# A change to a kernel

A Trainium2 kernel in raw Bass. Each change is traced through the code before it is run; then its result is given, and at the end why.

## The inputs

The reference program's inputs, by name, type and shape:

~~~text
x: float32 [32, 256, 256]
ctx_1024: float32 [32, 256, 256]
g_xattn: float32 [1]
g_ffn: float32 [1]
L0_xattn_Wq: float32 [256, 1024]
L0_xattn_Wkv: float32 [256, 2048]
L0_xattn_Wout: float32 [1024, 256]
L0_xattn_bout: float32 [256]
L0_ffn_ln1_g: float32 [256]
L0_ffn_ln1_b: float32 [256]
L0_ffn_w1: float32 [1024, 256]
L0_ffn_b1: float32 [1024]
L0_ffn_ln2_g: float32 [1024]
L0_ffn_ln2_b: float32 [1024]
L0_ffn_w2: float32 [256, 1024]
L0_ffn_b2: float32 [256]
~~~

## The kernel

This version passes the check below. Parts that the changes do not touch are left out, as marked.

~~~python
from contextlib import ExitStack
import concourse.bass as bass
from concourse import mybir
F32 = mybir.dt.float32
BF16 = mybir.dt.bfloat16
F16 = mybir.dt.float16
ALU = mybir.AluOpType
ACT = mybir.ActivationFunctionType
AX = mybir.AxisListType
P = 128
D = 256
H = 1024
KD = D // P
KH = H // P
T = 4
TOKENS = 32 * 256
S = TOKENS // (P * T)
LN_EPS = 1e-5
QEPS = 1e-5
QMAX = 127.0
ROUND = 1.5 * 2.0 ** 23
TINY = 2.0 ** -24
NPART = 3
NPROD = NPART * NPART
VEC = 4 * H // P
KINDS = 6
ROWS = 64
SETS = 6
def wait(engine, sem, value):
    if value > 0:
        engine.wait_ge(sem, value)
def live(k):
    return 0 <= k < S
def block_kernel(nc, x, ctx_in, g_x, g_f, Wkv, Wout, bout, ln1_g, ln1_b, w1, b1, ln2_g, ln2_b, w2, b2,
# ... lines 35 to 40 left out
    with stack:
        def sb(name, shape, dt=F32):
            return stack.enter_context(nc.sbuf_tensor(name, shape, dt))
        def sem(name):
            return stack.enter_context(nc.semaphore(name))
# ... lines 46 to 53 left out
        w2T = sb("w2T", [P, KH, D], F16)
# ... lines 55 to 58 left out
        deq = sb("deq", [P, 2])
        deq_inv = sb("deq_inv", [P, 2])
# ... lines 61 to 67 left out
        b2_rows = sb("b2_rows", [P, 2 * D], BF16)
        b1_rows = sb("b1_rows", [P, 2, H], BF16)
# ... lines 70 to 73 left out
        x1 = sb("x1", [P, SETS, T, D])
        res = sb("res", [P, 2, T, D])
        h1 = sb("h1", [P, T, D])
# ... lines 77 to 79 left out
        junk = sb("junk", [P, 2, H], BF16)
        y = sb("y", [P, 2, T, H])
        q2 = sb("q2", [P, T, H], F16)
        q2T = sb("q2T", [P, T, KH, P], F16)
        bn = sb("bn", [P, T, 6])
        gap1 = sb("gap1", [P, T])
        mean1 = sb("mean1", [P, T])
        usum = sb("usum", [P, T])
# ... lines 88 to 107 stand in the diff
        wv_raw, wout_raw = lend(u, 0, KD), lend(u, 1, KH)
        w1_raw, w2_raw = lend(y[:, 1, :, :], 0, KH), lend(y[:, 1, :, :], 1, KD)
        wvT = lend(y[:, 0, :, :], 0, KH)
        slot_a, slot_b, slot_c = [stack.enter_context(nc.psum_tensor(n, [P, 1024], F32))
                                  for n in ("slot_a", "slot_b", "slot_c")]
        bank_q = stack.enter_context(nc.psum_tensor("bank_q", [P, 512], F32))
        bank_f = stack.enter_context(nc.psum_tensor("bank_f", [P, 512], F32))
        parts_q = parts[:, :, 0:KINDS * NPROD].rearrange("p t (q j) -> p t q j", q=KINDS)
        stat_t = stat[:, :, :].rearrange("p q t -> p t q")
        wv_in, wout_in, w1_in, w2_in = sem("wv_in"), sem("wout_in"), sem("w1_in"), sem("w2_in")
        gates_in, vec_in = sem("gates_in"), sem("vec_in")
        g1_in, g2_in = sem("g1_in"), sem("g2_in")
        parts_out, rows_in, bout_in = sem("parts_out"), sem("rows_in"), sem("bout_in")
        consts, rows_zero, vec_zero = sem("consts"), sem("rows_zero"), sem("vec_zero")
        wv_turned, wv_copied = sem("wv_turned"), sem("wv_copied")
        wvo_done, wvo_copied = sem("wvo_done"), sem("wvo_copied")
        tanh_done = sem("tanh_done")
        prep = sem("prep")
        vec_split = sem("vec_split")
        wabs_done, wsum_done = sem("wabs_done"), sem("wsum_done")
        wscaled = sem("wscaled")
        wround_steps, wround_done = sem("wround_steps"), sem("wround_done")
        wT_done, wT_copied = sem("wT_done"), sem("wT_copied")
        x_loaded = [sem("x_loaded0"), sem("x_loaded1")]
        c_loaded = [sem("c_loaded0"), sem("c_loaded1")]
        stored = [sem("stored0"), sem("stored1")]
        q1T_in = sem("q1T_in")
        q2T_in = [sem(f"q2T_in{t}") for t in range(T)]
        ctxT_done, ctxT_copied = sem("ctxT_done"), sem("ctxT_copied")
        attn_done, x1_done = sem("attn_done"), sem("x1_done")
        bn_done, join_steps, var1_done = sem("bn_done"), sem("join_steps"), sem("var1_done")
        var2_done, rstd_done, std_done = sem("var2_done"), sem("rstd_done"), sem("std_done")
# ... lines 140 to 159 stand in the diff
        block = stack.enter_context(nc.Block())
        @block.sync
        def _(sp):
# ... lines 163 to 165 left out
            def load_x(k):
                wait(sp, x1_done, 2 * (k - 1))
                sp.dma_start(x_in[:, k % 2, :], x_v[k]).then_inc(x_loaded[k % 2], 16)
            def turn_first(k):
                wait(sp, q1_done, k + 1)
                wait(sp, hid_done, T * k)
                sp.dma_start_transpose(q1T[:, :, :], q1[:, :, :].rearrange("p t d -> p (t d)")) \
                    .then_inc(q1T_in, 16)
            def turn_second(k, t):
                wait(sp, q2_done, T * k + t + 1)
                wait(sp, ffn_done, T * (k - 1) + t + 1)
                sp.dma_start_transpose(q2T[:, t, :, :], q2[:, t, :]).then_inc(q2T_in[t], 16)
            def store(k, h):
                cols = slice(h * T * D // 2, (h + 1) * T * D // 2)
                wait(sp, final_done, T * k + 2 * h + 2)
# ... lines 181 to 228 left out
            sp.wait_ge(stored[0], 16 * S)
            sp.wait_ge(stored[1], 16 * S)
        @block.gpsimd
        def _(pool):
            nc.gpsimd.memset(vec[:, :], 0.0).then_inc(vec_zero, 1)
            nc.gpsimd.memset(ident_f[:, :], 0.0).then_inc(consts, 1)
            nc.gpsimd.memset(ones_f[:, :], 1.0).then_inc(consts, 1)
            pool.wait_ge(consts, 2)
            nc.gpsimd.affine_select(out=ident_f[:, :], in_=ident_f[:, :], compare_op=ALU.not_equal,
                                    fill=1.0, base=0, pattern=[[-1, P]], channel_multiplier=1) \
                .then_inc(consts, 1)
            pool.wait_ge(consts, 3)
            nc.gpsimd.tensor_copy(ident_b[:, :], ident_f[:, :]).then_inc(consts, 1)
            nc.gpsimd.memset(ones_b[:, :], 1.0).then_inc(consts, 1)
            nc.gpsimd.memset(bout_rows[:, :], 0.0).then_inc(rows_zero, 1)
            nc.gpsimd.memset(half_neg[:, :, :], -0.5).then_inc(consts, 1)
# ... lines 245 to 261 stand in the diff
                def gain_first(k):
                    wait(pool, x1_done, 2 * k + 2)
                    wait(pool, q1_done, k)
                    nc.gpsimd.tensor_tensor(
                        h1[:, :, :], x1[:, k % SETS, :, :],
                        g1_bc[:, :].unsqueeze(1).to_broadcast([P, T, D]), ALU.mult) \
                        .then_inc(gain1_done, 1)
                def gain(k, t):
                    wait(pool, q2_done, T * (k - 2) + t + 1)
# ... lines 271 to 278 stand in the diff
                        two = slice(2 * h, 2 * h + 2)
                        pool.wait_ge(x1_done, h + 1)
                        op = nc.gpsimd.tensor_tensor(
                            h1[:, two, :], x1[:, 0, two, :],
                            g1_bc[:, :].unsqueeze(1).to_broadcast([P, 2, D]), ALU.mult)
                    op.then_inc(gain1_done, 1)
# ... lines 285 to 300 stand in the diff
                body(i)
        @block.scalar
        def _(act):
            act.wait_ge(vec_zero, 1)
            at = 0
            for v in (b1, ln2_g, ln2_b, bout, ln1_g, ln1_b, b2):
                act.dma_start(vec[at:at + v.shape[0] // VEC, :],
                              v.rearrange("(p n) -> p n", n=VEC)).then_inc(vec_in, 16)
                at += v.shape[0] // VEC
            act.dma_start(tg[:, 0:1], g_x.rearrange("(a n) -> a n", a=1).to_broadcast([P, 1])) \
                .then_inc(gates_in, 16)
            act.dma_start(tg[:, 1:2], g_f.rearrange("(a n) -> a n", a=1).to_broadcast([P, 1])) \
                .then_inc(gates_in, 16)
            for n, slot in enumerate((slot_a, slot_b)):
                act.wait_ge(wv_turned, n + 1)
                nc.scalar.copy(wvT[:, 4 * n:4 * n + 4, :].rearrange("p k d -> p (k d)"), slot[:, :]) \
                    .then_inc(wv_copied, 1)
# ... lines 318 to 324 stand in the diff
                half = slice(512 * h, 512 * (h + 1))
                wait(act, ctxT_done, 2 * k + h + 1)
                wait(act, attn_done, 2 * (k - 1) + h + 1)
                nc.scalar.copy(ctxT[:, half], bank_q[:, :]).then_inc(ctxT_copied, 1)
            take_context(0, 0)
            take_context(0, 1)
            act.wait_ge(wvo_done, 1)
            nc.scalar.copy(wvo[:, :, :].rearrange("p k d -> p (k d)"), slot_c[:, 0:KD * D]) \
                .then_inc(wvo_copied, 1)
            def weight_copy(w, n):
                dst = w1T[:, n, :] if w == 0 else \
                    w2T[:, 4 * n:4 * n + 4, :].rearrange("p k d -> p (k d)")
                act.wait_ge(wT_done, 2 * w + n + 1)
                nc.scalar.activation(dst, (slot_a, slot_b)[n][:, :], ACT.Copy, bias=-ROUND) \
                    .then_inc(wT_copied, 1)
# ... lines 340 to 363 stand in the diff
                    wait(act, gain2_done, T * (i - 1) + t + 1)
# ... lines 365 to 371 stand in the diff
                    wait(act, square_done, T * i + t - 1)
                    nc.scalar.activation(junk[:, t % 2, :], u[:, t, :], ACT.Square, scale=-float(H),
                                         bias=usum[:, t:t + 1], accum_out=usq[:, t:t + 1]) \
                        .then_inc(square_done, 1)
# ... lines 376 to 392 left out
                if i == 0:
                    take_context(2, 0)
                    take_rows()
# ... lines 396 to 409 stand in the diff
                if live(i + 3) and i > 0:
                    take_context(i + 3, 0)
                if live(i):
                    gelu(1)
                    square(1)
                    gelu(2)
# ... lines 416 to 426 stand in the diff
        def _(dve):
            dve.wait_ge(vec_in, 16 * 7)
            nc.vector.tensor_copy(vec_parts[:, 0, :], vec[:, :]).then_inc(prep, 1)
            dve.wait_ge(prep, 1)
            nc.vector.tensor_tensor(vec_rest[:, :], vec[:, :], vec_parts[:, 0, :], ALU.subtract) \
# ... lines 432 to 435 left out
            nc.vector.tensor_tensor(vec_rest[:, :], vec_rest[:, :], vec_parts[:, 1, :],
                                    ALU.subtract).then_inc(prep, 1)
# ... lines 438 to 441 left out
            def sum_weights(w):
                dve.wait_ge((w1_in, w2_in)[w], 16)
                nc.vector.tensor_reduce(wsum[:, w:w + 1], raw(w), AX.X, ALU.add,
                                        apply_absolute_value=True).then_inc(wabs_done, 1)
            def scale_weights(w):
                one = slice(w, w + 1)
                base = 4 + 2 * w
# ... lines 449 to 451 left out
                dve.wait_ge(prep, base + 1)
                nc.vector.reciprocal(wscale[:, one], wmean[:, one]).then_inc(prep, 1)
                dve.wait_ge(prep, base + 2)
# ... lines 455 to 460 left out
                nc.vector.tensor_scalar(deq_inv[:, one], wscale[:, one], QMAX * TINY, None, ALU.mult) \
                    .then_inc(wscaled, 1)
            def round_weights(w, n):
                if n == 0:
                    dve.wait_ge(prep, 6 + 2 * w)
                    nc.vector.tensor_scalar(raw(w), raw(w), wscale[:, w:w + 1], ROUND, ALU.mult,
                                            ALU.add).then_inc(wround_steps, 1)
                else:
                    dve.wait_ge(wround_steps, w + 1)
# ... lines 470 to 502 stand in the diff
                        wait(dve, x_loaded[k % 2], 16 * (k // 2 + 1))
                    nc.vector.scalar_tensor_tensor(
                        out=x1[:, k % SETS, 2 * h:2 * h + 2, :].rearrange("p t d -> p (t d)"),
                        in0=attention_bank(k, h), scalar=tg[:, 0:1],
                        in1=x_in[:, k % 2, 512 * h:512 * (h + 1)], op0=ALU.mult, op1=ALU.add) \
                        .then_inc(x1_done, 1)
                def statistics(k, t):
                    if t % 2 == 0:
                        wait(dve, x1_done, 2 * k + t // 2 + 1)
                        wait(dve, join_steps, 3 * k)
# ... lines 513 to 515 left out
                def join(k, n):
                    if n == 0:
                        wait(dve, bn_done, k + 1)
                        wait(dve, std_done, i + 2)
                        wait(dve, split_steps, split_count(i))
                        nc.vector.tensor_tensor(mean1[:, :], bn[:, :, 1], bn[:, :, 4], ALU.add)
                        nc.vector.tensor_tensor(gap1[:, :], bn[:, :, 1], bn[:, :, 4], ALU.subtract)
                        nc.vector.tensor_tensor(var[:, 0, :], bn[:, :, 2], bn[:, :, 5], ALU.add) \
                            .then_inc(join_steps, 1)
                    elif n == 1:
                        wait(dve, join_steps, 3 * k + 1)
                        nc.vector.tensor_scalar(stat[:, 0, :], mean1[:, :], -0.5, None, ALU.mult)
                        nc.vector.tensor_tensor(gap1[:, :], gap1[:, :], gap1[:, :], ALU.mult) \
                            .then_inc(join_steps, 1)
                    elif n == 2:
                        wait(dve, join_steps, 3 * k + 2)
                        nc.vector.scalar_tensor_tensor(
                            out=var[:, 0, :], in0=gap1[:, :], scalar=D / 4.0, in1=var[:, 0, :],
                            op0=ALU.mult, op1=ALU.add).then_inc(join_steps, 1)
                    else:
                        wait(dve, join_steps, 3 * k + 3)
                        nc.vector.tensor_scalar(var[:, 0, :], var[:, 0, :], (1.0 + LN_EPS) / D,
                                                LN_EPS * LN_EPS, ALU.mult, ALU.add) \
                            .then_inc(var1_done, 1)
                def shift_first(k):
                    wait(dve, gain1_done, k + 1)
                    wait(dve, shift1_done, k + 1)
# ... lines 543 to 577 stand in the diff
                    wait(dve, gain2_done, T * k + t + 1)
# ... lines 579 to 620 stand in the diff
                    if t == 0:
# ... lines 622 to 628 stand in the diff
                    scale_weights(0)
                    round_weights(0, 0)
# ... lines 631 to 634 left out
                if i == -2:
# ... lines 636 to 642 left out
                        join(0, n)
                    scale_weights(1)
# ... lines 645 to 660 stand in the diff
                    for n in range(4):
# ... lines 662 to 673 stand in the diff
                    residual(2, 1)
                    statistics(2, 2)
# ... lines 676 to 748 stand in the diff
                    for k in range(KD):
                        turned = nc.tensor.transpose(
                            slot[:, m * D + k * P:m * D + (k + 1) * P],
                            wv_raw[:, k, (4 * n + m) * P:(4 * n + m + 1) * P], ident_f[:, :])
                turned.then_inc(wv_turned, 1)
# ... lines 754 to 760 stand in the diff
                    c = h * T * KD // 2 + b
                    turned = nc.tensor.transpose(bank_q[:, b * P:(b + 1) * P],
                                                 c_in[:, k % 2, c * P:(c + 1) * P],
                                                 ident_f[:, :])
                turned.then_inc(ctxT_done, 1)
            turn_context(0, 0)
# ... lines 767 to 778 left out
            def turn_weights(w, n):
# ... lines 780 to 782 left out
                slot = (slot_a, slot_b)[n]
# ... lines 784 to 789 left out
            turn_context(0, 1)
            sum_weights(0)
            combine(1).then_inc(wvo_done, 1)
            def body(i):
                def attention(k, h):
# ... lines 795 to 801 stand in the diff
                        acc = attention_bank(k, h)[:, (t % 2) * D:(t % 2 + 1) * D]
                        nc.tensor.matmul(acc, ones_b[:, :], bout_rows[:, :], start=True, stop=False)
                        for j in range(KD):
                            b = t * KD + j
                            product = nc.tensor.matmul(acc, ctxT[:, b * P:(b + 1) * P], wvo[:, j, :],
                                                       start=False, stop=(j == KD - 1))
                    product.then_inc(attn_done, 1)
                def turn_rows():
                    wait(pe, split_steps, split_count(i))
                    wait(pe, h1_done, min(i + 1, S))
                    wait(pe, y_done, T * (i - 1))
                    for a in range(2):
                        turned = nc.tensor.transpose(
                            slot_c[:, a * P // 2:(a + 1) * P // 2].bitcast(BF16),
                            parts[:, 2 * a:2 * a + 2, :].rearrange("p t r -> p (t r)"),
                            ident_b[:, :])
                    turned.then_inc(rows_done, 1)
                def correction(k, t):
# ... lines 820 to 826 stand in the diff
                def shift_first(k):
# ... lines 828 to 834 stand in the diff
                    slot = (slot_a, slot_b)[t % 2]
# ... lines 836 to 863 stand in the diff
                    attention(0, 0)
                    attention(0, 1)
                    sum_weights(1)
                    return
                if i == -2:
                    turn_context(1, 0)
# ... lines 870 to 873 left out
                if i == -1:
# ... lines 875 to 878 left out
                    pe.wait_ge(wscaled, 2)
# ... lines 880 to 885 left out
                if i == 0:
                    turn_rows()
                    pe.wait_ge(wT_copied, 4)
                    hidden(0)
                    shift_first(1)
                    hidden(1)
                    attention(2, 0)
                    attention(2, 1)
                    hidden(2)
                    turn_context(3, 0)
# ... lines 896 to 910 stand in the diff
                    correction(i - 1, 1)
                if live(i):
                    hidden(1)
                if live(i - 1):
# ... lines 915 to 934 stand in the diff
        'L0_ffn_ln1_g', 'L0_ffn_ln1_b', 'L0_ffn_w1', 'L0_ffn_b1', 'L0_ffn_ln2_g', 'L0_ffn_ln2_b',
        'L0_ffn_w2', 'L0_ffn_b2']
def kernel(**inputs):
# ... lines 938 to 948 left out
    shape = inputs['x'].shape
# ... lines 950 to 953 left out
~~~

## The check

Each version is built for the chip and then run in the instruction-level simulator with its race detector on. The run must end, and the outputs must be finite and agree with the reference within bounds. A version can fail by a data race, a semaphore race, a deadlock, NaN or inf, wrong values, a read of memory that it has not written, or a refusal by the build. The simulator fills memory that was never written with NaN and refuses most reads of bytes that still belong to an earlier tile.

## Change 1, to the kernel above

~~~diff
--- before.py
+++ after.py
@@ -88,20 +88,15 @@
         usq = sb("usq", [P, T])
         var = sb("var", [P, 2, T])
         rstd = sb("rstd", [P, 2, 2, T])
-        amax1 = sb("amax1", [P, T])
-        amax1_g = sb("amax1_g", [P, T])
-        amax1_inv = sb("amax1_inv", [P, T])
-        s1 = sb("s1", [P, T])
-        d1 = sb("d1", [P, 2, T])
-        amax2 = sb("amax2", [P, T])
-        amax2_g = sb("amax2_g", [P, T])
-        amax2_inv = sb("amax2_inv", [P, T])
-        s2 = sb("s2", [P, T])
-        d2 = sb("d2", [P, 2, T])
+        amax = sb("amax", [P, 2, T])
+        amax_g = sb("amax_g", [P, 2, T])
+        amax_inv = sb("amax_inv", [P, 2, T])
+        scale = sb("scale", [P, 2, T])
+        d12 = sb("d12", [P, 2, 2, T])
         stat = sb("stat", [P, KINDS, T])
         rest = sb("rest", [P, T, KINDS])
         parts = sb("parts", [P, T, ROWS], BF16)
-        rows = sb("rows", [P, 2, P], BF16)
+        rows = sb("rows", [P, 2, 2, P], BF16)
         def lend(buffer, half, blocks):
             return buffer[:, 2 * half:2 * half + 2, :].rearrange("p t n -> p (t n)") \
                 .rearrange("p (k n) -> p k n", k=blocks)
@@ -140,20 +135,22 @@
         split_steps = sem("split_steps")
         rows_done, rows_copied = sem("rows_done"), sem("rows_copied")
         gain1_done, shift1_done, h1_done = sem("gain1_done"), sem("shift1_done"), sem("h1_done")
-        first_steps, first_ready = sem("first_steps"), sem("first_ready")
+        amax1_done = sem("amax1_done")
+        scale_steps, scales_ready = sem("scale_steps"), sem("scales_ready")
         q1_done = sem("q1_done")
         hid_done, gelu_done, square_done = sem("hid_done"), sem("gelu_done"), sem("square_done")
         gain2_done, corr_done, y_done = sem("gain2_done"), sem("corr_done"), sem("y_done")
         amax2_done = sem("amax2_done")
-        second_steps, second_ready = sem("second_steps"), sem("second_ready")
         q2_done = sem("q2_done")
         ffn_done, final_done = sem("ffn_done"), sem("final_done")
         def attention_bank(k, h):
-            if h == 1 and k < 3:
+            if h == 0:
+                return bank_q[:, :]
+            if k < 3:
                 return slot_c[:, 512:1024] if k == 0 else bank_f[:, :]
-            return bank_q[:, :]
-        def second_count(k, pair):
-            return k + 1 if k < S - 1 else k + 1 + pair
+            return slot_b[:, 0:512]
+        def scales_after(i):
+            return i + 2 if i < S else S + 3
         bodies = range(-3, S + 2)
         def split_count(i):
             return 5 * (i + 2)
@@ -245,17 +242,18 @@
             nc.gpsimd.memset(parts[:, :, :], 0.0).then_inc(consts, 1)
             nc.gpsimd.memset(stat[:, :, :], 0.0).then_inc(consts, 1)
             nc.gpsimd.memset(var[:, :, :], 1.0).then_inc(consts, 1)
+            nc.gpsimd.memset(amax[:, :, :], 1.0).then_inc(consts, 1)
             nc.gpsimd.memset(ln1_rows[:, :].bitcast(F32), 0.0).then_inc(rows_zero, 1)
             nc.gpsimd.memset(b2_rows[:, :].bitcast(F32), 0.0).then_inc(rows_zero, 1)
             nc.gpsimd.memset(b1_rows[:, :, :].bitcast(F32), 0.0).then_inc(rows_zero, 1)
             nc.gpsimd.memset(ln2_rows[:, :, :].bitcast(F32), 0.0).then_inc(rows_zero, 1)
-            pool.wait_ge(consts, 9)
+            pool.wait_ge(consts, 10)
             def body(i):
                 def root(j):
                     wait(pool, var1_done, min(j + 2, S))
                     wait(pool, var2_done, j)
-                    wait(pool, first_ready, min(j, S))
-                    wait(pool, second_ready, j - 2)
+                    wait(pool, std_done, j + 1)
+                    wait(pool, scales_ready, scales_after(j - 2))
                     nc.gpsimd.tensor_tensor(rstd[:, j % 2, :, :], var[:, :, :], half_neg[:, :, :],
                                             ALU.pow) \
                         .then_inc(rstd_done, 1)
@@ -271,8 +269,42 @@
                     wait(pool, gelu_done, T * k + t + 1)
                     nc.gpsimd.tensor_tensor(y[:, k % 2, t, :], u[:, t, :], g2_bc[:, :],
                                             ALU.mult).then_inc(gain2_done, 1)
+                def variance(k):
+                    wait(pool, square_done, T * k + T)
+                    wait(pool, std_done, i + 2)
+                    wait(pool, split_steps, split_count(i))
+                    nc.gpsimd.tensor_scalar(stat[:, 2, :], usum[:, :], -1.0 / H, None, ALU.mult)
+                    nc.gpsimd.tensor_scalar(var[:, 1, :], usq[:, :], 1.0 / float(H) ** 3, LN_EPS,
+                                            ALU.mult, ALU.add).then_inc(var2_done, 1)
+                def deviations():
+                    wait(pool, rstd_done, i + 2)
+                    wait(pool, split_steps, split_count(i - 1))
+                    nc.gpsimd.tensor_tensor(stat[:, 1:4:2, :], var[:, :, :], rstd[:, i % 2, :, :],
+                                            ALU.mult).then_inc(std_done, 1)
+                def split(n):
+                    shape = [P, T, KINDS, NPART]
+                    if n == 0:
+                        wait(pool, std_done, min(i + 2, S + 2))
+                        wait(pool, join_steps, 3 * min(i + 2, S))
+                        wait(pool, scales_ready, scales_after(i - 1))
+                        wait(pool, rows_done, i + 1)
+                    else:
+                        wait(pool, split_steps, split_count(i - 1) + n)
+                    if n % 2 == 0:
+                        value = (stat_t, rest[:, :, :], rest[:, :, :])[n // 2]
+                        op = nc.gpsimd.tensor_copy(
+                            parts_q[:, :, :, 3 * (n // 2):3 * (n // 2) + 3],
+                            value.unsqueeze(3).to_broadcast(shape))
+                    else:
+                        value = (stat_t, rest[:, :, :])[n // 2]
+                        op = nc.gpsimd.tensor_tensor(rest[:, :, :], value,
+                                                     parts_q[:, :, :, 3 * (n // 2)], ALU.subtract)
+                    op.then_inc(split_steps, 1)
                 if -1 <= i <= S:
-                    wait(pool, split_steps, split_count(i))
+                    deviations()
+                if -1 <= i <= S + 1:
+                    for n in range(5):
+                        split(n)
                 if i == -2:
                     pool.wait_ge(g1_in, 16)
                     for h in range(2):
@@ -285,16 +317,14 @@
                 if i == 0:
                     pool.wait_ge(g2_in, 16)
                 if live(i - 1):
-                    if i > 1:
-                        gain(i - 1, 2)
                     gain(i - 1, 3)
                 if live(i + 1) and i > -1:
                     gain_first(i + 1)
                 if live(i):
                     gain(i, 0)
                     gain(i, 1)
-                if i == 0:
-                    gain(0, 2)
+                    gain(i, 2)
+                    variance(i)
                 if -1 <= i + 1 <= S:
                     root(i + 1)
             for i in bodies:
@@ -318,7 +348,7 @@
             act.wait_ge(vec_split, 1)
             act.dma_start(parts_dram[:, :].rearrange("j (p n) -> p j n", p=P), vec_parts[:, :, :]) \
                 .then_inc(parts_out, 16)
-            act.wait_ge(consts, 9)
+            act.wait_ge(consts, 10)
             act.wait_ge(gates_in, 32)
             nc.scalar.activation(tg[:, :], tg[:, :], ACT.Tanh).then_inc(tanh_done, 1)
             def take_context(k, h):
@@ -340,24 +370,24 @@
             def body(i):
                 def quantise_first(k, t):
                     if t == 0:
-                        wait(act, first_ready, k + 1)
+                        wait(act, scales_ready, scales_after(k - 1))
                         wait(act, q1T_in, 16 * k)
                     op = nc.scalar.activation(q1[:, t, :], h1[:, t, :], ACT.Copy,
-                                              scale=s1[:, t:t + 1])
+                                              scale=scale[:, 0, t:t + 1])
                     if t == T - 1:
                         op.then_inc(q1_done, 1)
                 def quantise(k, t):
-                    wait(act, second_ready, second_count(k, t // 2))
+                    wait(act, scales_ready, k + 3 + (t // 2 if k == S - 1 else 0))
                     wait(act, q2T_in[t], 16 * k)
                     nc.scalar.activation(q2[:, t, :], y[:, k % 2, t, :], ACT.Copy,
-                                         scale=s2[:, t:t + 1]).then_inc(q2_done, 1)
+                                         scale=scale[:, 1, t:t + 1]).then_inc(q2_done, 1)
                 def take_rows():
                     wait(act, rows_done, i + 2)
-                    wait(act, shift1_done, min(i + 1, S))
-                    wait(act, corr_done, T * (i - 1))
-                    wait(act, hid_done, T * min(i, S))
-                    wait(act, ffn_done, T * (i - 2))
-                    nc.scalar.copy(rows[:, :, :].rearrange("p a n -> p (a n)"),
+                    wait(act, shift1_done, i)
+                    wait(act, corr_done, T * (i - 2))
+                    wait(act, hid_done, T * (i - 1))
+                    wait(act, ffn_done, T * (i - 3))
+                    nc.scalar.copy(rows[:, i % 2, :, :].rearrange("p a n -> p (a n)"),
                                    slot_c[:, 0:P].bitcast(BF16)).then_inc(rows_copied, 1)
                 def gelu(t):
                     wait(act, hid_done, T * i + t + 1)
@@ -365,7 +395,7 @@
                     if t == 0:
                         wait(act, var2_done, i)
                     nc.scalar.activation(u[:, t, :], (slot_a, slot_b)[t % 2][:, :], ACT.Gelu,
-                                         scale=d1[:, i % 2, t:t + 1], accum_out=usum[:, t:t + 1]) \
+                                         scale=d12[:, (i - 1) % 2, 0, t:t + 1], accum_out=usum[:, t:t + 1]) \
                         .then_inc(gelu_done, 1)
                 def square(t):
                     wait(act, gelu_done, T * i + t + 1)
@@ -396,14 +426,16 @@
                     take_context(2, 1)
                 if live(i - 2):
                     quantise(i - 2, 0)
+                    if i == S + 1:
+                        quantise(i - 2, 1)
+                        quantise(i - 2, 2)
+                        quantise(i - 2, 3)
+                if i > 0:
+                    take_rows()
+                if live(i - 2) and i <= S:
                     quantise(i - 2, 1)
-                if 0 < i <= S:
-                    take_rows()
-                if live(i - 2):
                     quantise(i - 2, 2)
                     quantise(i - 2, 3)
-                if i == S + 1:
-                    take_rows()
                 if live(i):
                     gelu(0)
                     square(0)
@@ -416,11 +448,13 @@
                     square(2)
                 if i == 0:
                     take_context(3, 0)
+                if live(i + 3) and i > 0:
+                    take_context(i + 3, 1)
                 if live(i):
                     gelu(3)
                     square(3)
-                if live(i + 3) and i > -3:
-                    take_context(i + 3, 1)
+                if i == 0:
+                    take_context(3, 1)
             for i in bodies:
                 body(i)
         @block.vector
@@ -470,33 +504,6 @@
                     nc.vector.tensor_scalar(raw(w), raw(w), ROUND + 1.0, ROUND - 1.0, ALU.min,
                                             ALU.max).then_inc(wround_done, 1)
             def body(i):
-                def deviations():
-                    wait(dve, rstd_done, i + 2)
-                    wait(dve, split_steps, split_count(i - 1))
-                    nc.vector.tensor_tensor(stat[:, 1:4:2, :], var[:, :, :], rstd[:, i % 2, :, :],
-                                            ALU.mult) \
-                        .then_inc(std_done, 1)
-                def split(n):
-                    shape = [P, T, KINDS, NPART]
-                    if n == 0:
-                        wait(dve, std_done, min(i + 2, S + 2))
-                        wait(dve, join_steps, 3 * min(i + 2, S))
-                        wait(dve, first_ready, min(i + 1, S))
-                        wait(dve, second_ready, second_count(i - 2, 1))
-                        wait(dve, var2_done, min(i, S))
-                        wait(dve, rows_done, i + 1)
-                    else:
-                        wait(dve, split_steps, split_count(i - 1) + n)
-                    if n % 2 == 0:
-                        value = (stat_t, rest[:, :, :], rest[:, :, :])[n // 2]
-                        op = nc.vector.tensor_copy(
-                            parts_q[:, :, :, 3 * (n // 2):3 * (n // 2) + 3],
-                            value.unsqueeze(3).to_broadcast(shape))
-                    else:
-                        value = (stat_t, rest[:, :, :])[n // 2]
-                        op = nc.vector.tensor_tensor(rest[:, :, :], value,
-                                                     parts_q[:, :, :, 3 * (n // 2)], ALU.subtract)
-                    op.then_inc(split_steps, 1)
                 def residual(k, h):
                     wait(dve, attn_done, 2 * k + h + 1)
                     if h == 0:
@@ -543,35 +550,10 @@
                     nc.vector.tensor_tensor(h1[:, :, :].rearrange("p t d -> p (t d)"),
                                             h1[:, :, :].rearrange("p t d -> p (t d)"),
                                             slot_c[:, :], ALU.add).then_inc(h1_done, 1)
-                def first(k, n):
-                    if n == 0:
-                        wait(dve, h1_done, k + 1)
-                        nc.vector.tensor_reduce(amax1[:, :], h1[:, :, :], AX.X, ALU.max,
-                                                apply_absolute_value=True).then_inc(first_steps, 1)
-                    elif n == 1:
-                        wait(dve, first_steps, 4 * k + 1)
-                        nc.vector.tensor_tensor(amax1_g[:, :], amax1[:, :], rstd[:, i % 2, 0, :],
-                                                ALU.mult).then_inc(first_steps, 1)
-                    elif n == 2:
-                        wait(dve, first_steps, 4 * k + 2)
-                        nc.vector.tensor_scalar(amax1_g[:, :], amax1_g[:, :], QEPS, None, ALU.max) \
-                            .then_inc(first_steps, 1)
-                    elif n == 3:
-                        wait(dve, first_steps, 4 * k + 3)
-                        nc.vector.reciprocal(amax1_inv[:, :], amax1_g[:, :]).then_inc(first_steps, 1)
-                    else:
-                        wait(dve, first_steps, 4 * k + 4)
-                        wait(dve, gelu_done, T * (k - 1))
-                        wait(dve, q1_done, k)
-                        if k == 0:
-                            dve.wait_ge(wscaled, 1)
-                        nc.vector.tensor_scalar(stat[:, 4, :], amax1_inv[:, :], deq_inv[:, 0:1], None,
-                                                ALU.mult)
-                        nc.vector.tensor_scalar(d1[:, k % 2, :], amax1_g[:, :], deq[:, 0:1], None,
-                                                ALU.mult)
-                        nc.vector.scalar_tensor_tensor(
-                            out=s1[:, :], in0=amax1_inv[:, :], scalar=QMAX * TINY,
-                            in1=rstd[:, i % 2, 0, :], op0=ALU.mult, op1=ALU.mult).then_inc(first_ready, 1)
+                def first_max(k):
+                    wait(dve, h1_done, k + 1)
+                    nc.vector.tensor_reduce(amax[:, 0, :], h1[:, :, :], AX.X, ALU.max,
+                                            apply_absolute_value=True).then_inc(amax1_done, 1)
                 def row(k, t):
                     line = y[:, k % 2, t, :]
                     wait(dve, corr_done, T * k + t + 1)
@@ -579,42 +561,38 @@
                     nc.vector.tensor_tensor(line, line, slot_c[:, :], ALU.add).then_inc(y_done, 1)
                 def row_max(k, t):
                     wait(dve, y_done, T * k + t + 1)
-                    nc.vector.tensor_reduce(amax2[:, t:t + 1], y[:, k % 2, t, :], AX.X, ALU.max,
+                    nc.vector.tensor_reduce(amax[:, 1, t:t + 1], y[:, k % 2, t, :], AX.X, ALU.max,
                                             apply_absolute_value=True).then_inc(amax2_done, 1)
-                def second(k, n, those=slice(0, T)):
-                    base = 4 * (k + those.start // 2)
-                    if n == 0:
-                        wait(dve, amax2_done, T * k + those.stop)
-                        nc.vector.tensor_tensor(amax2_g[:, those], amax2[:, those],
-                                                rstd[:, i % 2, 1, those], ALU.mult).then_inc(second_steps, 1)
-                    elif n == 1:
-                        wait(dve, second_steps, base + 1)
-                        nc.vector.tensor_scalar(amax2_g[:, those], amax2_g[:, those], QEPS, None,
-                                                ALU.max).then_inc(second_steps, 1)
-                    elif n == 2:
-                        wait(dve, second_steps, base + 2)
-                        if k == 0:
-                            dve.wait_ge(wscaled, 2)
-                        nc.vector.reciprocal(amax2_inv[:, those], amax2_g[:, those]) \
-                            .then_inc(second_steps, 1)
-                        nc.vector.tensor_scalar(d2[:, k % 2, those], amax2_g[:, those], deq[:, 1:2],
-                                                None, ALU.mult).then_inc(second_steps, 1)
-                    else:
-                        wait(dve, second_steps, base + 4)
-                        wait(dve, q2_done, T * (k - 1) + those.stop)
-                        nc.vector.tensor_scalar(stat[:, 5, those], amax2_inv[:, those],
-                                                deq_inv[:, 1:2], None, ALU.mult)
-                        nc.vector.scalar_tensor_tensor(
-                            out=s2[:, those], in0=amax2_inv[:, those], scalar=QMAX * TINY,
-                            in1=rstd[:, i % 2, 1, those], op0=ALU.mult, op1=ALU.mult) \
-                            .then_inc(second_ready, 1)
-                def variance(k):
-                    wait(dve, square_done, T * k + T)
-                    wait(dve, std_done, i + 2)
+                def scales(kinds=slice(0, 2), those=slice(0, T)):
+                    shape = [P, kinds.stop - kinds.start, those.stop - those.start]
+                    base = 3 * (i + 1 + (those.start > 0))
+                    one = (slice(None), kinds, those)
+                    power = rstd[:, i % 2, kinds, those]
+                    if kinds.start == 0:
+                        wait(dve, amax1_done, i + 2)
+                    wait(dve, amax2_done, T * (i - 1) + those.stop)
+                    wait(dve, rstd_done, i + 2)
                     wait(dve, split_steps, split_count(i))
-                    nc.vector.tensor_scalar(stat[:, 2, :], usum[:, :], -1.0 / H, None, ALU.mult)
-                    nc.vector.tensor_scalar(var[:, 1, :], usq[:, :], 1.0 / float(H) ** 3, LN_EPS,
-                                            ALU.mult, ALU.add).then_inc(var2_done, 1)
+                    nc.vector.tensor_tensor(amax_g[one], amax[one], power, ALU.mult) \
+                        .then_inc(scale_steps, 1)
+                    wait(dve, scale_steps, base + 1)
+                    nc.vector.tensor_scalar(amax_g[one], amax_g[one], QEPS, None, ALU.max) \
+                        .then_inc(scale_steps, 1)
+                    wait(dve, scale_steps, base + 2)
+                    nc.vector.reciprocal(amax_inv[one], amax_g[one]).then_inc(scale_steps, 1)
+                    wait(dve, gelu_done, T * i)
+                    nc.vector.tensor_tensor(d12[:, i % 2, kinds, those], amax_g[one],
+                                            deq[:, kinds].unsqueeze(2).to_broadcast(shape), ALU.mult)
+                    wait(dve, scale_steps, base + 3)
+                    wait(dve, q1_done, min(i + 1, S))
+                    wait(dve, q2_done, T * (i - 2) + those.stop)
+                    nc.vector.tensor_tensor(stat[:, kinds.start + 4:kinds.stop + 4, those],
+                                            amax_inv[one],
+                                            deq_inv[:, kinds].unsqueeze(2).to_broadcast(shape),
+                                            ALU.mult)
+                    nc.vector.scalar_tensor_tensor(
+                        out=scale[one], in0=amax_inv[one], scalar=QMAX * TINY, in1=power,
+                        op0=ALU.mult, op1=ALU.mult).then_inc(scales_ready, 1)
                 def final(k, t):
                     if t % 2 == 0:
                         wait(dve, ffn_done, T * k + t + 2)
@@ -622,7 +600,7 @@
                         wait(dve, stored[k % 2], 32 * (k // 2))
                     nc.vector.scalar_tensor_tensor(
                         out=res[:, k % 2, t, :], in0=bank_f[:, D * (t % 2):D * (t % 2 + 1)],
-                        scalar=d2[:, k % 2, t:t + 1], in1=x1[:, k % SETS, t, :], op0=ALU.mult,
+                        scalar=d12[:, (k + 1) % 2, 1, t:t + 1], in1=x1[:, k % SETS, t, :], op0=ALU.mult,
                         op1=ALU.add).then_inc(final_done, 1)
                 if i == -3:
                     sum_weights(0)
@@ -645,16 +623,14 @@
                     round_weights(1, 0)
                     return
                 if i == -1:
-                    deviations()
-                    for n in range(5):
-                        split(n)
                     residual(1, 0)
                     statistics(1, 0)
                     statistics(1, 1)
                     round_weights(1, 1)
                     shift_first(0)
-                    for n in range(5):
-                        first(0, n)
+                    first_max(0)
+                    dve.wait_ge(wscaled, 2)
+                    scales()
                     residual(1, 1)
                     statistics(1, 2)
                     statistics(1, 3)
@@ -662,12 +638,9 @@
                         join(1, n)
                     return
                 if i == 0:
-                    deviations()
-                    for n in range(5):
-                        split(n)
                     shift_first(1)
-                    for n in range(5):
-                        first(1, n)
+                    first_max(1)
+                    scales()
                     residual(2, 0)
                     statistics(2, 0)
                     statistics(2, 1)
@@ -676,73 +649,55 @@
                     statistics(2, 3)
                     for n in range(4):
                         join(2, n)
-                    variance(0)
-                    return
-                splitting = i <= S + 1
-                if i <= S:
-                    deviations()
-                if splitting:
-                    split(0)
+                    return
                 if live(i + 2):
                     residual(i + 2, 0)
-                if splitting:
-                    split(1)
-                if live(i + 2):
                     statistics(i + 2, 0)
-                if splitting:
-                    split(2)
-                if live(i + 2):
                     statistics(i + 2, 1)
-                if splitting:
-                    split(3)
-                if live(i - 3):
-                    final(i - 3, 2)
-                if splitting:
-                    split(4)
-                if live(i - 3):
-                    final(i - 3, 3)
-                if live(i + 2):
                     residual(i + 2, 1)
                     statistics(i + 2, 2)
                     statistics(i + 2, 3)
+                if i == S + 2:
+                    final(i - 3, 2)
+                    final(i - 3, 3)
                 if live(i - 1):
                     row(i - 1, 0)
                     row_max(i - 1, 0)
+                    if live(i - 3):
+                        final(i - 3, 2)
+                        final(i - 3, 3)
                     row(i - 1, 1)
                     row_max(i - 1, 1)
                     if i == S:
-                        for n in range(4):
-                            second(i - 1, n, slice(0, 2))
+                        scales(slice(1, 2), slice(0, 2))
                     row(i - 1, 2)
                     row_max(i - 1, 2)
-                if live(i - 1):
                     row(i - 1, 3)
                     row_max(i - 1, 3)
+                if i == S + 1:
+                    final(i - 3, 2)
+                    final(i - 3, 3)
                 if live(i - 2):
                     final(i - 2, 0)
                     final(i - 2, 1)
                 if live(i + 1):
                     shift_first(i + 1)
-                for n in range(4):
-                    if live(i + 2):
+                if live(i + 2):
+                    for n in range(4):
                         join(i + 2, n)
-                if live(i):
-                    variance(i)
                 if live(i + 1):
-                    first(i + 1, 0)
-                for n in range(4):
-                    if i == S:
-                        second(i - 1, n, slice(2, 4))
-                    elif live(i - 1):
-                        second(i - 1, n)
-                    if live(i + 1):
-                        first(i + 1, n + 1)
+                    first_max(i + 1)
+                    scales()
+                if i == S - 1:
+                    scales(slice(1, 2))
+                if i == S:
+                    scales(slice(1, 2), slice(2, 4))
             for i in bodies:
                 body(i)
             body(S + 2)
         @block.tensor
         def _(pe):
-            pe.wait_ge(consts, 9)
+            pe.wait_ge(consts, 10)
             pe.wait_ge(wv_in, 16)
             for n, slot in enumerate((slot_a, slot_b)):
                 for m in range(4):
@@ -754,7 +709,7 @@
             def turn_context(k, h):
                 if h == 0:
                     wait(pe, c_loaded[k % 2], 16 * (k // 2 + 1))
-                    wait(pe, x1_done, 2 * k)
+                    wait(pe, x1_done, 2 * k - 1)
                 else:
                     wait(pe, ctxT_copied, 2 * k + 1)
                 for b in range(T * KD // 2):
@@ -795,7 +750,7 @@
                     if h == 0:
                         wait(pe, ctxT_copied, 2 * k + 2)
                     elif k > 2:
-                        wait(pe, x1_done, 2 * k + 1)
+                        wait(pe, gelu_done, T * (k - 2))
                     else:
                         wait(pe, x1_done, 2 * k)
                     for t in (2 * h, 2 * h + 1):
@@ -820,7 +775,7 @@
                     wait(pe, rows_copied, k + 3)
                     wait(pe, y_done, T * k + t)
                     for n in range(2):
-                        terms = nc.tensor.matmul(slot_c[:, 512 * n:512 * (n + 1)], rows[:, t // 2, :],
+                        terms = nc.tensor.matmul(slot_c[:, 512 * n:512 * (n + 1)], rows[:, (k + 1) % 2, t // 2, :],
                                                  ln2_rows[:, t % 2, 512 * n:512 * (n + 1)],
                                                  start=True, stop=True)
                     terms.then_inc(corr_done, 1)
@@ -828,7 +783,7 @@
                     wait(pe, rows_copied, k + 1)
                     wait(pe, y_done, T * (k - 1))
                     for a in range(2):
-                        terms = nc.tensor.matmul(slot_c[:, 512 * a:512 * (a + 1)], rows[:, a, :],
+                        terms = nc.tensor.matmul(slot_c[:, 512 * a:512 * (a + 1)], rows[:, (k - 1) % 2, a, :],
                                                  ln1_rows[:, :], start=True, stop=True)
                     terms.then_inc(shift1_done, 1)
                 def hidden(t):
@@ -836,28 +791,29 @@
                     if t == 0:
                         wait(pe, q1T_in, 16 * (i + 1))
                         wait(pe, rows_copied, i + 2)
+                    if t == 1 and i > 0:
+                        wait(pe, x1_done, 2 * min(i + 3, S))
                     wait(pe, gelu_done, T * i + t - 1)
                     for n in range(2):
                         half = slice(512 * n, 512 * (n + 1))
-                        nc.tensor.matmul(slot[:, half], rows[:, t // 2, :], b1_rows[:, t % 2, half],
-                                         start=True, stop=False)
+                        nc.tensor.matmul(slot[:, half], rows[:, i % 2, t // 2, :],
+                                         b1_rows[:, t % 2, half], start=True, stop=False)
                         for k in range(KD):
                             product = nc.tensor.matmul(slot[:, half], q1T[:, t * KD + k, :],
                                                        w1T[:, k, half], start=False,
                                                        stop=(k == KD - 1))
                     product.then_inc(hid_done, 1)
-                def second_product(k, pair):
-                    wait(pe, final_done, T * k + 2 * pair)
-                    for t in (2 * pair, 2 * pair + 1):
-                        acc = bank_f[:, (t % 2) * D:(t % 2 + 1) * D]
-                        wait(pe, q2T_in[t], 16 * (k + 1))
-                        for j in range(KH):
-                            nc.tensor.matmul(acc, q2T[:, t, j, :], w2T[:, j, :], start=(j == 0),
-                                             stop=False)
-                        wait(pe, rows_copied, k + 4)
-                        nc.tensor.matmul(acc, rows[:, pair, :],
-                                         b2_rows[:, (t % 2) * D:(t % 2 + 1) * D], start=False,
-                                         stop=True).then_inc(ffn_done, 1)
+                def second_product(k, t):
+                    acc = bank_f[:, D * (t % 2):D * (t % 2 + 1)]
+                    wait(pe, final_done, T * k + 2 * (t // 2))
+                    wait(pe, q2T_in[t], 16 * (k + 1))
+                    for j in range(KH):
+                        nc.tensor.matmul(acc, q2T[:, t, j, :], w2T[:, j, :], start=(j == 0),
+                                         stop=False)
+                    wait(pe, rows_copied, k + 4)
+                    nc.tensor.matmul(acc, rows[:, k % 2, t // 2, :],
+                                     b2_rows[:, D * (t % 2):D * (t % 2 + 1)], start=False,
+                                     stop=True).then_inc(ffn_done, 1)
                 if i == -3:
                     pe.wait_ge(wvo_copied, 1)
                     pe.wait_ge(bout_in, 16)
@@ -896,15 +852,18 @@
                     hidden(3)
                     turn_context(3, 1)
                     attention(3, 0)
-                    return
-                if live(i + 2):
-                    attention(i + 2, 1)
+                    attention(3, 1)
+                    return
+                if live(i + 3):
+                    turn_context(i + 3, 0)
                 if i <= S + 1:
                     turn_rows()
+                if live(i - 3):
+                    second_product(i - 3, 2)
                 if live(i - 1):
                     correction(i - 1, 0)
-                if live(i + 3) and i > -3:
-                    turn_context(i + 3, 0)
+                if live(i - 3):
+                    second_product(i - 3, 3)
                 if live(i):
                     hidden(0)
                 if live(i - 1):
@@ -915,20 +874,20 @@
                     correction(i - 1, 2)
                 if live(i):
                     hidden(2)
+                if live(i + 3):
+                    turn_context(i + 3, 1)
                 if live(i - 1):
                     correction(i - 1, 3)
+                if live(i):
+                    hidden(3)
                 if live(i - 2):
                     second_product(i - 2, 0)
-                if live(i):
-                    hidden(3)
+                    second_product(i - 2, 1)
                 if live(i + 1):
                     shift_first(i + 1)
-                if live(i + 3) and i > -3:
-                    turn_context(i + 3, 1)
-                if live(i - 2):
-                    second_product(i - 2, 1)
                 if live(i + 3):
                     attention(i + 3, 0)
+                    attention(i + 3, 1)
             for i in bodies:
                 body(i)
 _INS = ['x', 'ctx_1024', 'g_xattn', 'g_ffn', 'L0_xattn_Wkv', 'L0_xattn_Wout', 'L0_xattn_bout',
~~~

### Trace

**Step 1. Hunks in order.**
- Buffers: `amax1/2`, `s1/s2`, `d1/d2` become `amax`, `amax_g`, `amax_inv`, `scale`, `d12`; `rows` gains a second slot.
- Semaphores: `first_*` and `second_*` become `amax1_done`, `scale_steps`, `scales_ready`; `attention_bank` puts half 1 in `slot_b[:, 0:512]` for k >= 3; `scales_after` is new.
- Pool: memset of `amax` (consts to 10); `root` waits changed; `variance`, `deviations`, `split` move here from Vector; `gain` reordered.
- Scalar: `quantise*` read `scale`; `take_rows` gets new waits and slot `i % 2`, and is issued whenever `i > 0`; gelu reads `d12`; `take_context` moves.
- Vector: the `first` and `second` chains become `first_max` and `scales`; `final` reads `d12`; the body is reordered.
- Tensor: changed waits in `turn_context`, `attention`, `hidden`; row slots; `second_product` is per t; the body is reordered.

**Step 2. `scales` counts.** S = 8192/512 = 16. Full calls run at i = -1..14, a kind-1 call at i = 15, and two half calls at i = 16. `scales_ready` therefore ends at 16 + 1 + 2 = 19. `scales_after(-1)` = 1, `scales_after(15)` = 17, and `scales_after(16)` = S + 3 = 19, all consistent. `scale_steps` has three increments per call and base `3 * (i + 1 + (those.start > 0))`: 0 at i = -1, 51 and 54 at i = 16. Consistent too.

**Step 3. Is `amax` or `rstd` read unwritten at i = -1?** `amax` is set to 1.0 before `pool.wait_ge(consts, 10)`; Vector waits `rstd_done` 1, raised by `root(-1)` after that. `rstd[:, 1]` is the slot written, since -1 % 2 = 1. `dve.wait_ge(wscaled, 2)` covers `deq`. Nothing is unwritten here.

**Step 4. `d12` lifetime.** `scales` at i writes slot i % 2. Gelu of tile i+1 reads `(i + 1 - 1) % 2`, the same slot; final of tile i-1 reads `(k + 1) % 2` = i % 2. The kind-0 overwrite two bodies later waits `gelu_done` T*i, which ends tile i-1. The kind-1 overwrite follows `final(i-3, 2)` and `final(i-3, 3)` on Vector and waits `amax2_done` T*(i-1) + `those.stop`, last raised by a `row_max` issued after both; at i = 16 both are issued ahead of `row_max(15, 1)`, which gives the 62 that the first half call waits for. The slots hold.

**Step 5. Work moved to Pool.** Does `split` still see `stat[:, 2, :]` after losing `wait(dve, var2_done, ...)`? The writer is now Pool's `variance(i-1)`, and `root(i)` before it waits `var2_done` i. `deviations` waits `rstd_done` i+2, which `root(i)` supplies. `variance` waits `std_done` i+2 and `split_steps` 5(i+2). `root(j)` protects `rstd` through `std_done` j+1 and `scales_after(j-2)`. The operands are SBUF only, so the Trainium skill's PSUM page ban on GpSimd touching PSUM is respected.

**Step 6. `slot_b` as an attention bank.** `attention(i+3, 1)` waits `gelu_done` T*(i+1), so gelu of tile i has read both halves. The next `hidden(1)` in body i+1 waits `x1_done` 2*(i+4), the count after `residual(i+3, 1)`. In body 1 that is 8, reached by `residual(3, 1)`, which Vector issues before any row. Reader and writer of the bank are kept apart. `turn_context(k, 0)` waits `x1_done` 2k-1, exactly after `residual(k-1, 0)` frees `bank_q`.

**Step 7. Does a middle trip block? Take i = 5.** Tensor: `turn_context(8,0)`, `turn_rows`, `second_product(2,2)`, `correction(4,0)`, `second_product(2,3)`, `hidden(0)`. The products need `final_done` 10, from Vector body 4, and q2T of tile 2, quantised in Scalar body 4. Vector does `row(4,0)`, then `final(2,2)` on `ffn_done` 12, which those products give. `take_context(8,1)` sits before `gelu(3)`, and Tensor turns it before `hidden(3)`. Pool's `gain(4,3)` follows `split`, needing `scales_ready` 6 from Vector body 4. No cycle in the steady state.

**Step 8. `rows` slots and `take_rows`.** Slot i % 2 was last written at i-2. Its readers were `shift_first(i-1)`, whose count is i; `correction(i-3)`, count T*(i-2); `hidden` of tile i-2, count T*(i-1); and `second_product(i-4)`, count T*(i-3). The waits match these for a middle trip:
`wait(act, shift1_done, i)`, `wait(act, corr_done, T * (i - 2))`, `wait(act, hid_done, T * (i - 1))`, `wait(act, ffn_done, T * (i - 3))`.

**Step 9. The last trip of `take_rows`.** `bodies = range(-3, S + 2)` ends at 17, and `if i > 0: take_rows()` issues it there. Its waits at i = 17 are `rows_done` 19, `corr_done` 60, `hid_done` 64, `ffn_done` 56 and `shift1_done` 17.
`rows_done`: `turn_rows` runs through i = S + 1, reaching 19. `corr_done` and `hid_done` each total 64. `ffn_done` 56 is tile 13's last product, issued in body 16.
Can `shift1_done` reach 17? `terms.then_inc(shift1_done, 1)` fires once per `shift_first`. Body 0 issues `shift_first(1)`; later bodies issue it under `if live(i + 1)`, so k = 2..15. Tile 0's call falls in lines left out, but Vector's `shift_first(k)` waits `shift1_done` k+1 and the old gate was `min(i + 1, S)`, both consistent with one per tile. The total is 16. The clamp to S is gone, so 17 is never reached.

**Step 10. Does anything need that trip?** `second_product(15, 0)` waits `rows_copied` k+4 = 19, which only `take_rows` at i = 17 provides. Without it `ffn_done` stops at 60 plus nothing for tile 15, `final(15, 0)` on Vector waits for 62, and `sp.wait_ge(stored[1], 16 * S)` never passes. Scalar itself also stands at the unsatisfied wait, with its quantise calls for tile 15 already issued ahead.

**Step 11. Remaining places.** The other last-trip clamps hold: `hidden(1)` uses `min(i + 3, S)`, `scales` uses `min(i + 1, S)` on `q1_done`, and Pool's `split` uses `scales_after(16)` = 19. Tensor operands `rows[:, slot, pair, :]` are [P, P], as before.

**Step 12. Weighing.** No race or unwritten read was found in the preceding trips. The unreachable count of 17 on `shift1_done` holds on every schedule and blocks the last tile's output. The forecast is a hang at the end of the run.

Verdict before the run: it deadlocks (chance of passing: 4 in 100).

### Result

The version deadlocked.

~~~text
DeadlockException: Deadlock detected!
simulate(): machine quiescent with 7 timeline(s) still parked — deadlock:
  Core 0: ACT is stuck at I-2054 (EventSemaphore, just before kernel.py:390): shift1_done (Sem153) is 16 and must be >= 17. Everything found on this core that adds to it has run; PE I-5215 (Matmult, kernel.py:786) is the last in program order.
  Core 0: PE is stuck at I-5425 (Matmult, kernel.py:814): rows_copied (Sem151) is 18 and must be >= 19. ACT I-2056 (TensorCopy, kernel.py:390) would add 1, but comes 2 instructions after I-2054, where ACT is stuck.
  Core 0: PL is stuck at I-5452 (EventSemaphore, just after kernel.py:295): barrier_Pool_Activation_PE_DVE_SP_gather (Sem96) is 0 and must be >= 4. ACT I-5443 (Drain, just after kernel.py:390) would add 1, but comes 4 instructions after I-2054, where ACT is stuck; 3 more instructions would add to it.
  Core 0: DVE is stuck at I-3306 (EventSemaphore, just before kernel.py:601): ffn_done (Sem167) is 60 and must be >= 62. PE I-5425 (Matmult, kernel.py:814) would add 1, but PE is stuck at it; 1 more instruction would add to it.
  Core 0: SP is stuck at I-429 (DMACopy, kernel.py:178): final_done (Sem168) is 60 and must be >= 62. DVE I-3307 (TensorScalarPtr, kernel.py:601) would add 1, but comes 1 instruction after I-3306, where DVE is stuck; 3 more instructions would add to it.
~~~

## Trying a fix

Step 9 found this fault. The message shows ACT needing `shift1_done` 17 where only 16 exist, leaving PE at `rows_copied` 18 of 19. The new `wait(act, shift1_done, i)` lost its cap; a repair caps it at S while keeping the last `take_rows()`.

~~~diff
--- before.py
+++ after.py
@@ -384,5 +384,5 @@
                 def take_rows():
                     wait(act, rows_done, i + 2)
-                    wait(act, shift1_done, i)
+                    wait(act, shift1_done, min(i, S))
                     wait(act, corr_done, T * (i - 2))
                     wait(act, hid_done, T * (i - 1))
~~~

Only trip 17 changes: its wait falls to 16, the total, and tile 16 has no `shift_first` to protect. The other waits there, `rows_done` 19, `corr_done` 60, `hid_done` 64 and `ffn_done` 56, are reachable and cover the readers of slot 1. The copy gives `rows_copied` 19, so both last pairs of products and `final(15, 2)` in body 18 can follow. The risk left is a race or wrong value in the tail, which the hang hid. Chance of passing: 90 in 100.

The patched version deadlocked.

~~~text
DeadlockException: Deadlock detected!
simulate(): machine quiescent with 7 timeline(s) still parked — deadlock:
  Core 0: DVE is stuck at I-3310 (TensorScalarPtr, kernel.py:601): ffn_done (Sem167) is 62 and must be >= 64. Everything found on this core that adds to it has run; PE I-5437 (Matmult, kernel.py:814) is the last in program order.
  Core 0: PE is stuck at I-5446 (EventSemaphore, just after kernel.py:814): barrier_Pool_Activation_PE_DVE_SP_release (Sem97) is 0 and must be >= 1. PL I-5453 (EventSemaphore) would add 4, but comes 1 instruction after I-5452, where PL is stuck.
  Core 0: PL is stuck at I-5452 (EventSemaphore, just after kernel.py:295): barrier_Pool_Activation_PE_DVE_SP_gather (Sem96) is 2 and must be >= 4. DVE I-5447 (Drain, just after kernel.py:601) would add 1, but comes 3 instructions after I-3310, where DVE is stuck; 1 more instruction would add to it.
[cut]
~~~

### A second try, on top of the first

The first fault is gone: ACT passed trip 17, and `ffn_done` rose from 60 to 62. A second fault that it hid now shows. DVE waits for 64 in `final(15, 2)`, and everything that adds to `ffn_done` has run; PE is already at the closing barrier. The rest of the message is cut. The change split each tile's products: `second_product(i - 2, 0)` and `second_product(i - 2, 1)` run in one trip, while `second_product(i - 3, 2)` and `second_product(i - 3, 3)` run in the next. For tile 15 that next trip is i = 18, but `bodies` ends at 17. Vector has an extra `body(S + 2)`; Tensor has none, so 15 * 4 + 2 = 62. Tensor needs the same extra trip. Widening `bodies` would also give Pool and Scalar a trip they do not need.

~~~diff
--- before.py
+++ after.py
@@ -891,4 +891,5 @@
             for i in bodies:
                 body(i)
+            body(S + 2)
 _INS = ['x', 'ctx_1024', 'g_xattn', 'g_ffn', 'L0_xattn_Wkv', 'L0_xattn_Wout', 'L0_xattn_bout',
         'L0_ffn_ln1_g', 'L0_ffn_ln1_b', 'L0_ffn_w1', 'L0_ffn_b1', 'L0_ffn_ln2_g', 'L0_ffn_ln2_b',
~~~

In Tensor's body 18 only `live(i - 3)` holds, and `turn_rows` is off, so exactly two products are added and `ffn_done` ends at 64. They wait `final_done` 62, which `final(15, 1)` gives in Vector body 17, and `rows_copied` 19, already reached. Slot 1 of `rows` is the one written at trip 17. The transposes of `q2` for pieces 2 and 3 rest on left-out Sync lines, which likely still issue them. A race or wrong value remains possible. Chance of passing: 90 in 100.

The patched version passed the check.

The run confirms both edits together; it was not made on a chip. The patch cures both hangs and adds no other order: the added trip issues products that were missing, and the change's split across trips stays. The first forecast's "so both last pairs of products and `final(15, 2)` in body 18 can follow" was false for the second pair and for `final(15, 2)`, since Tensor had no such trip; the first pair did follow and took `ffn_done` to 62. The last forecast guessed at left-out Sync lines for the transposes.

## Why change 1 failed

A wait can ask for no more than its program issues. `shift_first` runs once per tile, and before the change `min(i + 1, S)` kept the wait within S. The second rule is that work moved to a later trip needs that trip on its own engine, or its last calls issued there in some other way: the old `second_product(k, pair)` finished tile 15 by body 17. Both rules come from the code and the messages. A chip would hang too: the Trainium skill's hang page lists unsatisfiable semaphore waits as a cause.

The trace in hindsight. The forecast was right, and step 9 decided it. It inferred tile 0's `shift_first` from left-out lines; the message's count settles that. Step 10's chain holds as well.

One fault was missed: steps 9 to 11 counted the waits of `take_rows` and other clamps at the last trip, but not what `final(15, 2)` asks of `ffn_done` in Vector's extra body. The first try missed it too, and its run exposed it.

To carry over. When a software pipeline's work is moved to a later body or a wait loses its clamp, count for every engine the last trip's wait value against the total increments its loop range can issue, and go on past the first shortfall.
